# A change to a kernel

A Trainium2 kernel in Tile for eight cores. Each change is traced through the code before it is run; then its result is given, and at the end why.

## The inputs

From the reference program:

~~~python
kernel_name = 'mk_adj_preln_d2_adj_r2_608ef7'
_drawn_inputs = setup_float32
def setup_float32(seed: int=0):
    np.random.seed(seed)
    _w = jnp.asarray
    def _rec_inputs():
        import jax
        import jax.numpy as jnp
        _gk = jax.random.key(0)
        x = -0.0002928 + 1 * jax.random.normal(jax.random.fold_in(_gk, 1), (4096, 256), jnp.float32)
        _a = jax.random.bernoulli(jax.random.fold_in(_gk, 2), 0.000976562, (4096, 4096))
        _a = jnp.logical_or(_a, jnp.swapaxes(_a, -1, -2))
        _a = jnp.logical_or(_a, jnp.eye(4096, dtype=bool))
        _af = _a.astype(jnp.float32)
        adj = _af
        return (x, adj)
    x, adj = _rec_inputs()
    def _L0_gnn_setup():
        import jax, jax.numpy as jnp
        import numpy as np
        N = 4096
        D = 256
        L = 2
        NEG_SLOPE = 0.01
        def _gat_layer(x, W, adj):
            proj = x @ W
            Wh, Ws = jnp.split(proj, 2, axis=-1)
            scores = Wh @ Ws.T
            a = jax.nn.softmax(scores, axis=-1) * adj
            out = a @ Wh
            out = out + x
            return jax.nn.leaky_relu(out, NEG_SLOPE)
        key = jax.random.key(0)
        k1, k2, k3 = jax.random.split(key, 3)
        inputs = jax.random.normal(k1, (N, D), dtype=jnp.float32)
        adj = jax.random.randint(k2, (N, N), 0, 2).astype(jnp.float32)
        W_stack = jax.random.normal(k3, (L, D, 2 * D), dtype=jnp.float32) * (1.0 / np.sqrt(D))
        return {'inputs': inputs, 'adj': adj, 'W_stack': W_stack}
    _L0_gnn_all = _L0_gnn_setup()
    _L0_gnn_in = {k: v for k, v in _L0_gnn_all.items() if k in ('W_stack',)}
    del _L0_gnn_all
    def _L1_gnn_setup():
        import jax, jax.numpy as jnp
        import numpy as np
        N = 4096
        IN_C = 256
        OUT_C = 256
        key = jax.random.key(0)
        k1, k2, k3 = jax.random.split(key, 3)
        adj_matrix = jax.random.uniform(k1, (N, N), dtype=jnp.float32)
        x = jax.random.uniform(k2, (N, IN_C), dtype=jnp.float32)
        weight = jax.random.uniform(k3, (IN_C, OUT_C), dtype=jnp.float32) / 4 - 0.125
        return {'x': x, 'adj_matrix': adj_matrix, 'weight': weight}
    _L1_gnn_all = _L1_gnn_setup()
    _L1_gnn_in = {k: v for k, v in _L1_gnn_all.items() if k in ('weight',)}
    del _L1_gnn_all
    return {'x': x, 'adj': adj, 'L0_gnn_W_stack': _L0_gnn_in['W_stack'], 'L1_gnn_weight': _L1_gnn_in['weight']}
def setup_float32(seed=0):
    import zlib
    import numpy as np
    out = dict(_drawn_inputs(seed))
    spreads = {}
    factors = {'L0_gnn_W_stack': 3.848}
    for name, (base, spread) in spreads.items():
        noise = np.random.default_rng([zlib.crc32(name.encode()), seed]).standard_normal(out[name].shape)
        drawn = base * np.exp(spread * noise) if base else spread * noise
        out[name] = jnp.asarray(drawn.astype(out[name].dtype))
    for name, factor in factors.items():
        out[name] = (out[name] * factor).astype(out[name].dtype)
    return out
def setup_inputs():
    return {k: jnp.asarray(v).astype(jnp.bfloat16) for k, v in setup_float32(0).items()}
~~~

## The kernel

This version passes the check below.

~~~python
from contextlib import ExitStack
import concourse.bass as bass
import concourse.tile as tile
from concourse import mybir
from concourse.libnrt import PhysicalAddress, get_dma_mask_from_physical, logical_to_physical_core_id
BF = mybir.dt.bfloat16
HF = mybir.dt.float16
F32 = mybir.dt.float32
U32 = mybir.dt.uint32
AF = mybir.ActivationFunctionType
ALU = mybir.AluOpType
AX = mybir.AxisListType
ET = mybir.EngineType
N, D, R, T = 4096, 256, 8, 4
P = 128
EPS = 1e-5
SLOPE = 0.01
def input_shard_spec():
    rows = (("core_a", "core_b", "hbm"), None)
    return {"x": rows, "adj": rows}
def kernel(tc, ins, outs):
    nc = tc.nc
    out = outs[0]
    with ExitStack() as es_:
        pool = lambda name, bufs: es_.enter_context(tc.sbuf_pool(name=name, bufs=bufs))
        pspool = lambda name, bufs: es_.enter_context(tc.psum_pool(name=name, bufs=bufs))
        const, keep, work, ework = pool("const", 1), pool("keep", 1), pool("work", 2), pool("ework", 3)
        adjp, small, snd_p, hTp = pool("adjp", 4), pool("small", 3), pool("snd_p", 4), pool("hTp", 4)
        ep = pool("ep", 4)
        ps_s, ps_t, ps_o = pspool("ps_s", 4), pspool("ps_t", 2), pspool("ps_o", 2)
        kh = [[keep.tile([P, R, D], HF, name=f"kh{l}_{c}") for c in range(T)] for l in range(2)]
        ks = [[keep.tile([P, R, D], HF, name=f"ks{l}_{c}") for c in range(T)] for l in range(2)]
        gg = [keep.tile([P, R, D], HF, name=f"gg{c}") for c in range(T)]
        og = [kh[0][c][:].bitcast(BF) for c in range(T)]
        cc = es_.enter_context(tc.collective(
            replica_groups=[list(range(R))], shared_outs=[a[:] for a in (*kh[0], *kh[1], *ks[0], *ks[1], *gg)], sems=24,
        ))
        es_.enter_context(tc.manual_schedule(engines={ET.PE, ET.DVE, ET.Activation, ET.Pool, ET.SP}))
        nc.scalar.preload_act_table_set("natural_log_exp_and_others")
        x0 = keep.tile([P, T, D], BF, name="x0")
        xv = ins["x"].rearrange("(q p e) d -> p q e d", p=P, e=2)
        nc.sync.dma_start(out=x0[:, 0, :], in_=xv[:, 0, 0, :])
        wst = [const.tile([P, 2, 512], BF, name=f"wst{l}") for l in range(2)]
        wv = ins["L0_gnn_W_stack"].rearrange("l (k p) e -> l p k e", p=P)
        nc.sync.dma_start(out=wst[0][:], in_=wv[0])
        nc.sync.dma_start(out=x0[:, 1, :], in_=xv[:, 0, 1, :])
        nc.sync.dma_start(out=x0[:, 2:T, :], in_=xv[:, 1, :, :])
        adj = [None] * T
        def rows_of(t):
            return ins["adj"].rearrange("(q p e) n -> q e p n", p=P, e=2)[t // 2, t % 2]
        def load_adj(t, q=None, h=None):
            q = q or nc.gpsimd
            if h != 1:
                adj[t] = adjp.tile([P, N], BF, name="adj")
            src = rows_of(t)
            if h is None:
                q.dma_start(out=adj[t][:], in_=src)
                return
            cut = lambda a: a.rearrange("p (r h f) -> p r h f", r=R, h=2)[:, :, h, :]
            q.dma_start(out=cut(adj[t][:]), in_=cut(src))
        load_adj(0, nc.sync)
        zw = nc.const_aps.tensor(1.0, [P, 512], BF)
        ident = const.tile([P, P], BF, name="ident")
        nc.gpsimd.memset(ident[:], 0.0)
        nc.gpsimd.affine_select(
            out=ident[:], in_=ident[:], compare_op=ALU.not_equal, fill=1.0, base=0,
            pattern=[[-1, P]], channel_multiplier=1,
        )
        identh = const.tile([P, P], HF, name="identh")
        nc.vector.tensor_copy(identh[:], ident[:])
        identf = const.tile([P, P], F32, name="identf")
        nc.vector.tensor_copy(identf[:], ident[:])
        eps_t = const.tile([P, 1], F32, name="eps_t")
        nc.vector.memset(eps_t[:], EPS)
        warm = ps_o.tile([P, 512], F32, name="o")
        def keep_warm(k, w=512):
            for _ in range(k):
                nc.tensor.matmul(warm[:, 0:w], zw[:, 0:P], zw[:, 0:w], start=True, stop=True)
        keep_warm(7)
        at = [[keep.tile([P, R // 2, P, 2], BF, name=f"at{t}_{c}")[:] for c in range(T)] for t in range(T)]
        plain = (0,)
        pair = [gg[2 + q][:].bitcast(BF) for q in range(2)]
        resid = [[keep.tile([P, D], HF, name=f"res{t}") for t in range(T)]] * 2
        xr = [keep.tile([P, D], F32, name=f"xr{t}") for t in range(T)]
        qt = [[keep.tile([P, 2, P], HF, name=f"qt{t}") for t in range(T)]] * 2
        yown = [keep.tile([P, D], HF, name=f"yown{t}") for t in range(T)]
        fo = [y[:].bitcast(BF) for y in yown]
        dinv = keep.tile([P, T], F32, name="dinv")
        ldinv = keep.tile([P, T], F32, name="ldinv")
        deg = keep.tile([P, T], F32, name="deg")
        rdinv = keep.tile([P, T], F32, name="rdinv")
        def bcast(dst, src, sem):
            dst = dst if isinstance(dst, bass.AP) else dst[:]
            src = src if isinstance(src, bass.AP) else src[:]
            inc = cc.remote_dma_broadcast_einops(dst, src, remote_sem=cc.sems[sem], repeat="R p f -> S p R f")
            cc.wait_inc(cc.sems[sem], inc, acquire=[dst])
        def proj_a(l, t, early=0):
            tp = {0: ps_t, 1: ps_s, 2: ps_o}[early].tile([P, 2, P], HF, name=("tp", "s", "o")[early])
            for k in range(2):
                nc.tensor.transpose(tp[:, k, :], resid[l][t][:, k * P:(k + 1) * P], identh[:])
            hT = hTp.tile([P, 2, P], HF, name="hT")
            if l:
                nc.scalar.activation(out=hT[:], in_=tp[:], func=AF.Copy)
            else:
                nc.vector.tensor_copy(hT[:], tp[:])
            return hT
        def send_wh(l, t, snd):
            bcast(kh[l][t], snd[:, 0:D], 16 + l * T + t)
        def proj_b(l, t, hT, early=False):
            if early:
                pw, pj = (ps_s.tile([P, D], F32, name="s")[:] for _ in range(2))
            else:
                both = (ps_t if l else ps_o).tile([P, 512], F32, name="tp" if l else "o")
                pw, pj = both[:, D:], both[:, 0:D]
            snd = snd_p.tile([P, 512], HF, name="snd")
            for m in range(2):
                for k in range(2):
                    nc.tensor.matmul(
                        pw[:, m * P:(m + 1) * P], wst[l][:, k, D + m * P:D + (m + 1) * P], hT[:, k, :],
                        start=k == 0, stop=k == 1,
                    )
            if early:
                nc.scalar.activation(out=snd[:, D:], in_=pw, func=AF.Copy)
                bcast(ks[l][t], snd[:, D:], l * T + t)
            for k in range(2):
                nc.tensor.matmul(pj, hT[:, k, :], wst[l][:, k, 0:D], start=k == 0, stop=k == 1)
            if not early:
                nc.scalar.activation(out=snd[:, D:], in_=pw, func=AF.Copy)
                bcast(ks[l][t], snd[:, D:], l * T + t)
            nc.scalar.activation(out=snd[:, 0:D], in_=pj, func=AF.Copy)
            if not early:
                send_wh(l, t, snd)
            return snd
        def proj_c(l, t, snd):
            tq = ps_o.tile([P, 2, P], HF, name="o")
            for k in range(2):
                nc.tensor.transpose(tq[:, k, :], snd[:, k * P:(k + 1) * P], identh[:])
            nc.vector.tensor_copy(qt[l][t][:], tq[:])
        def by_rank(a, t):
            flat = a.rearrange("p k i h -> p (k i h)")
            return flat.rearrange("p (k h i) -> p k h i", h=2, i=P) if t in plain else a.rearrange("p k i h -> p k h i")
        def adj_tr(t, c, dve=False):
            tp = ps_t.tile([P, R, P], BF, name="tp")
            for r in range(R):
                o = r * 512 + c // 2 * 256 + c % 2
                nc.tensor.transpose(tp[:, r, :], adj[t][:, o:o + 2 * P - 1:2], ident[:])
            if dve:
                nc.vector.tensor_copy(by_rank(at[t][c], t), tp[:].rearrange("p (k h) i -> p k h i", h=2))
            else:
                nc.scalar.activation(
                    out=by_rank(at[t][c], t), in_=tp[:].rearrange("p (k h) i -> p k h i", h=2), func=AF.Copy
                )
        mv = small.tile([P, T, 2], F32, name="mv0")
        lv = small.tile([P, T], F32, name="lv0")
        sc = small.tile([P, T], F32, name="sc0")
        cent = [work.tile([P, D], F32, name="f32p" if t % 2 else "f32w") for t in range(T)]
        def ln_bn(t):
            bst = small.tile([P, 6], F32, name="ln_st")
            nc.vector.bn_stats(out=bst[:], in_=x0[:, t, :])
            nc.vector.bn_aggr(out=mv[:, t, :], in_=bst[:])
        def ln_rstd(a, b):
            nc.scalar.activation(out=lv[:, a:b], in_=mv[:, a:b, 1], func=AF.Ln, bias=eps_t[:])
            nc.scalar.activation(out=sc[:, a:b], in_=lv[:, a:b], func=AF.Exp, scale=-0.5)
        def ln_cent(t):
            nc.vector.tensor_scalar(
                out=cent[t][:], in0=x0[:, t, :], scalar1=mv[:, t, 0:1], scalar2=0.0, op0=ALU.subtract, op1=ALU.max
            )
        def ln_mul(t):
            nc.vector.tensor_scalar(out=resid[0][t][:], in0=cent[t][:], scalar1=sc[:, t:t + 1], scalar2=None, op0=ALU.mult)
        snds = []
        ln_bn(0)
        ln_rstd(0, 1)
        ln_cent(0)
        ln_mul(0)
        keep_warm(2, P)
        ln_bn(1)
        ln_rstd(1, 2)
        hT = proj_a(0, 0, True)
        keep_warm(4, P)
        snds.append(proj_b(0, 0, hT, True))
        ln_cent(1)
        ln_bn(2)
        ln_mul(1)
        keep_warm(2, P)
        ln_rstd(2, 3)
        hT = proj_a(0, 1, True)
        ln_cent(2)
        ln_bn(3)
        ln_mul(2)
        keep_warm(2, P)
        snds.append(proj_b(0, 1, hT, True))
        ln_rstd(3, 4)
        send_wh(0, 0, snds[0])
        load_adj(1, h=0)
        send_wh(0, 1, snds[1])
        proj_c(0, 0, snds[0])
        da = [keep.tile([P, D], F32, name=f"da{t}") for t in range(T - 1)]
        djunk = const.tile([P, 16, 64], BF, name="djunk")
        degq = keep.tile([P, 2, 4], F32, name="degq")
        dspread = keep.tile([P, 2, 4, 32], HF, name="dspread")
        ones = const.tile([P, 1], HF, name="ones")
        nc.gpsimd.memset(ones[:], 1.0)
        fold = const.tile([P, 32], F32, name="fold")
        nc.vector.reduce_sum(fold[:], ident[:].rearrange("p (b j) -> p j b", j=32), axis=AX.X)
        def degree_pool(t, b):
            a = da[t]
            nc.gpsimd.tensor_tensor(
                out=a[:], in0=adj[t][:, 0:D] if b == 1 else a[:], in1=adj[t][:, b * D:(b + 1) * D], op=ALU.add
            )
        def load_blocks(t):
            adj[t] = adjp.tile([P, N], BF, name="adj")
            blk = adj[t][:].rearrange("p (k a j) -> p k a j", a=4, j=64)
            src = rows_of(t).rearrange("(a i) (k b j) -> a b i k j", a=4, b=4, j=64)
            nc.gpsimd.memset(blk[0:32, 0, 0, 0:2], 0.0)
            for b in range(4):
                for a in range(4):
                    nc.sync.dma_start(out=blk[b * 32:(b + 1) * 32, :, a, :], in_=src[a, b])
        def block_tr(t, q, h):
            rs = slice(h * 4, h * 4 + 4)
            blk = adj[t][:].bitcast(U32).rearrange("p (r q f) -> p q r f", r=R, q=2)
            nc.vector.transpose(pair[q][:, rs].bitcast(U32), blk[:, q, rs, :])
            if h:
                view = pair[q].rearrange("p r (i e) -> p r i e", e=2)
                for e in range(2):
                    nc.gpsimd.tensor_copy(
                        at[t][2 * q + e],
                        view[:, :, :, e].rearrange("p (k h) i -> p k i h", h=2),
                    )
        def degree_q(t, a):
            src = adj[t][:].rearrange("p (k a j) -> p k a j", a=4, j=64)[:, :, a, :]
            nc.scalar.activation(out=djunk[:], in_=src, func=AF.Copy, accum_out=degq[:, t - 2, a:a + 1])
        def degree_sum(t):
            nc.scalar.activation(
                out=djunk[:, 0:4, :], in_=da[t][:].rearrange("p (a j) -> p a j", j=64), func=AF.Copy,
                accum_out=deg[:, t:t + 1],
            )
        def dinv_of(src, a, b):
            d1 = small.tile([P, T], F32, name="d1")
            nc.scalar.activation(out=d1[:, a:b], in_=src, func=AF.Ln, bias=1.0)
            nc.scalar.activation(out=dinv[:, a:b], in_=d1[:, a:b], func=AF.Exp, scale=-0.5)
            nc.scalar.activation(out=ldinv[:, a:b], in_=d1[:, a:b], func=AF.Copy, scale=-0.5)
            nc.scalar.activation(out=rdinv[:, a:b], in_=d1[:, a:b], func=AF.Exp, scale=0.5)
        def degree_spread():
            nc.vector.reduce_sum(degq[:, 0, :], da[2][:].rearrange("p (a j) -> p a j", a=4), axis=AX.X)
            for k in range(2):
                nc.vector.tensor_tensor(
                    out=dspread[:, k], in0=fold[:].unsqueeze(1).to_broadcast([P, 4, 32]),
                    in1=degq[:, k, :].unsqueeze(2).to_broadcast([P, 4, 32]), op=ALU.mult,
                )
        def degree_fin():
            pd = ps_o.tile([P, 2], F32, name="o")
            for k in range(2):
                nc.tensor.matmul(
                    pd[:, k:k + 1], dspread[:, k].rearrange("p a j -> p (a j)"), ones[:], start=True, stop=True
                )
            nc.vector.tensor_copy(deg[:, 2:T], pd[:])
            dinv_of(deg[:, 2:T], 2, T)
        order = ((0, 0), (0, 1), (1, 0), (1, 1), (0, 2), (1, 2), (0, 3), (2, 0), (1, 3), (2, 1), (2, 2), (2, 3))
        order2 = ((0, 0), (1, 0), (0, 1), (1, 1), (0, 2), (2, 0), (0, 3), (1, 2), (2, 1), (1, 3), (2, 2), (2, 3))
        items = [(l, *a) for l in range(2) for a in (*(order, order2)[l], *((3, c) for c in range(T)))]
        where = {it: [j for j in items if j[:2] == it[:2]].index(it) for it in items}
        viadma = (19, 21)
        starts = [[m for m in range(2, 8 * T) if m - (4 if m in viadma else 2) == n] for n in range(8 * T)]
        area = dict(i=0)
        ahead = (18,)
        scratch = {items[n]: nc.dram_tensor(f"scr{n}", (4, P, D), HF) for n in viadma}
        late = ((1, T - 1),)
        direct = ((0, T - 1), (1, T - 1))
        st = {}
        def s_stage(l, t, c, mid=None, pre=None):
            s = [ps_s.tile([P, 512], F32, name="s") for _ in range(2)]
            if (l, t) not in st:
                st[l, t] = dict(nm=keep.tile([P, T], F32, name=f"nm{l}{t}"), ls=keep.tile([P, 2 * T], F32, name=f"ls{l}{t}"), obs=[])
            d = st[l, t]
            i = where[l, t, c]
            nm = d["nm"]
            hm = small.tile([P, 2], F32, name="hm")
            for h in range(2):
                for k in range(2):
                    nc.tensor.matmul(
                        s[h][:], qt[l][t][:, k, :],
                        ks[l][c][:, h::2, k * P:(k + 1) * P], start=k == 0, stop=k == 1,
                    )
                nc.vector.reduce_max(hm[:, h:h + 1], s[h][:], axis=AX.X, negate=True)
                if mid and h == 0:
                    mid()
            nc.vector.tensor_tensor(out=nm[:, i:i + 1], in0=hm[:, 0:1], in1=hm[:, 1:2], op=ALU.min)
            if pre:
                pre()
            e = ep.tile([P, R // 2, P, 2], HF, name="e")
            moved = (l, t, c) in scratch
            ev = e[:].rearrange("p k i h -> p (k i h)")
            for h in range(2):
                eo, ei = by_rank(e[:], t)[:, :, h], s[h][:].rearrange("p (k i) -> p k i", i=P)
                if moved:
                    eo = ev.rearrange("p (b k j h) -> p k b j h", b=4, k=4, h=2)[:, :, :, :, h]
                    ei = s[h][:].rearrange("p (k b j) -> p k b j", b=4, k=4)
                nc.scalar.activation(
                    out=eo, in_=ei, func=AF.Exp, bias=nm[:, i:i + 1], accum_out=d["ls"][:, h * T + i:h * T + i + 1]
                )
            if moved:
                scr = scratch[l, t, c]
                nc.sync.dma_start(out=scr.ap().rearrange("b p x -> p b x"), in_=ev.rearrange("p (b x) -> p b x", b=4))
                if "t" not in area:
                    area["t"] = adjp.tile([P, N], BF, name="adj")[:].bitcast(HF).rearrange("p (s x) -> p s x", s=4)
                blk = area["t"][:, area["i"] % 3]
                area["i"] += 1
                nc.sync.dma_start(out=blk, in_=scr.ap().rearrange("b (i a) x -> (b i) (a x)", a=4))
                return blk
            return e
        def t_tr(e, t):
            tp = ps_t.tile([P, R // 2, P, 2], HF, name="tp")
            if t in plain:
                for r in sorted(range(R), key=lambda r: r % 2):
                    nc.tensor.transpose(by_rank(tp[:], t)[:, r // 2, r % 2], by_rank(e[:], t)[:, r // 2, r % 2], identh[:])
                return tp
            for k in range(R // 2):
                nc.tensor.transpose(
                    tp[:, k].rearrange("p i h -> p (i h)").bitcast(F32),
                    e[:, k].rearrange("p i h -> p (i h)").bitcast(F32), identf[:],
                )
            return tp
        def t_blocks(n):
            tr = area["t"][:, 3]
            nc.vector.transpose(
                tr.bitcast(U32).rearrange("p (k i a) -> p k a i", k=4, a=4),
                es.pop(n).bitcast(U32).rearrange("p (a k j) -> p k a j", a=4, k=4),
            )
            pts[n] = t_mul(*items[n], tr.rearrange("p (k i h) -> p k i h", k=4, h=2))
        def t_mul(l, t, c, tp):
            pt = ework.tile([P, R // 2, P, 2], HF, name="pt")
            nc.vector.tensor_tensor(out=pt[:], in0=tp if isinstance(tp, bass.AP) else tp[:], in1=at[t][c], op=ALU.mult)
            return pt
        def o_stage(l, t, c, pt):
            o = ps_o.tile([P, D], F32, name="o")
            for r in range(R):
                nc.tensor.matmul(o[:], by_rank(pt[:], t)[:, r // 2, r % 2], kh[l][c][:, r, :], start=r == 0, stop=r == R - 1)
            obs = st[l, t]["obs"]
            if len(obs) < T - 1 or (l, t) not in direct:
                ob = work.tile([P, D], F32, name=f"ob{len(obs)}")
                i = len(obs)
                scaled = "wl" in st[l, t] and (l, t) not in late
                st[l, t].setdefault("scaled", set()).update([i] * scaled)
                nc.scalar.activation(
                    out=ob[:], in_=o[:], func=AF.Copy, scale=st[l, t]["wl"][:, i:i + 1] if scaled else 1.0
                )
                obs.append(ob)
                return None
            return o
        def weights_a(l, t):
            d = st[l, t]
            d["nmin"] = small.tile([P, 1], F32, name="nmin")
            nc.vector.tensor_reduce(out=d["nmin"][:], in_=d["nm"][:], axis=AX.X, op=ALU.min)
            d["w"] = small.tile([P, 2, T], F32, name="w")
            for h in range(2):
                nc.scalar.activation(out=d["w"][:, h, :], in_=d["nm"][:], func=AF.Exp, scale=-1.0, bias=d["nmin"][:])
        def weights_b(l, t):
            d = st[l, t]
            junk = small.tile([P, 2 * T], F32, name="junk")
            lt = small.tile([P, 1], F32, name="lt")
            nc.vector.scalar_tensor_tensor(
                out=junk[:], in0=d["w"][:].rearrange("p h c -> p (h c)"), scalar=1.0, in1=d["ls"][:],
                op0=ALU.mult, op1=ALU.mult, accum_out=lt[:],
            )
            rl = small.tile([P, 1], F32, name="rl")
            nc.vector.reciprocal(rl[:], lt[:])
            wl = small.tile([P, T], F32, name="wl")
            nc.vector.tensor_scalar(out=wl[:], in0=d["w"][:, 0, :], scalar1=rl[:], scalar2=None, op0=ALU.mult)
            d["wl"] = wl
            d["acc"] = resid[l][t]
        def partial(l, t, i):
            d = st[l, t]
            na = hTp.tile([P, D], F32, name="acc")
            if (l, t) in late:
                nc.vector.scalar_tensor_tensor(
                    out=na[:], in0=d["obs"][i][:], scalar=d["wl"][:, i:i + 1], in1=d["acc"][:], op0=ALU.mult, op1=ALU.add
                )
            else:
                ob = d["obs"][i]
                if i not in d["scaled"]:
                    nc.gpsimd.tensor_scalar(
                        out=ob[:], in0=ob[:], scalar1=d["wl"][:, i:i + 1], scalar2=0.0, op0=ALU.mult, op1=ALU.add
                    )
                nc.gpsimd.tensor_tensor(out=na[:], in0=ob[:], in1=d["acc"][:], op=ALU.add)
            d["acc"] = na
        def finish(l, t, o):
            d = st[l, t]
            if o is None:
                pre = d["acc"]
            else:
                pre = work.tile([P, D], F32, name="f32p")
                nc.vector.scalar_tensor_tensor(
                    out=pre[:], in0=o[:], scalar=d["wl"][:, T - 1:T], in1=d["acc"][:], op0=ALU.mult, op1=ALU.add
                )
            if l == 0:
                nc.vector.scalar_tensor_tensor(out=resid[1][t][:], in0=pre[:], scalar=SLOPE, in1=pre[:], op0=ALU.mult, op1=ALU.max)
            else:
                d["pre"] = pre
        def finish_x(t):
            pre = st[1, t]["pre"]
            xo = work.tile([P, D], F32, name="f32w")
            if t == T - 1:
                nc.vector.scalar_tensor_tensor(out=xo[:], in0=pre[:], scalar=SLOPE, in1=pre[:], op0=ALU.mult, op1=ALU.max)
                nc.vector.tensor_tensor(out=xr[t][:], in0=xo[:], in1=x0[:, t, :], op=ALU.add)
            else:
                nc.scalar.activation(out=xo[:], in_=pre[:], func=AF.Relu, scale=1.0 - SLOPE)
                nc.gpsimd.tensor_scalar(out=pre[:], in0=pre[:], scalar1=SLOPE, scalar2=0.0, op0=ALU.mult, op1=ALU.add)
                nc.gpsimd.tensor_tensor(out=pre[:], in0=pre[:], in1=x0[:, t, :], op=ALU.add)
                nc.gpsimd.tensor_tensor(out=xr[t][:], in0=xo[:], in1=pre[:], op=ALU.add)
        def finish_f(t):
            d = st[1, t]
            bst = small.tile([P, 6], F32, name="ln_st")
            nc.vector.bn_stats(out=bst[:], in_=xr[t][:])
            mv = small.tile([P, 2], F32, name="g_mv")
            nc.vector.bn_aggr(out=mv[:], in_=bst[:])
            lv = small.tile([P, 1], F32, name="g_lv")
            nc.scalar.activation(out=lv[:], in_=mv[:, 1:2], func=AF.Ln, bias=eps_t[:])
            sc = small.tile([P, 1], F32, name="g_sc")
            nc.scalar.activation(out=sc[:], in_=lv[:], func=AF.Exp, scale=-0.5, bias=ldinv[:, t:t + 1])
            cen = work.tile([P, D], F32, name="f32w")
            nc.vector.tensor_scalar(
                out=cen[:], in0=xr[t][:], scalar1=mv[:, 0:1], scalar2=0.0, op0=ALU.subtract, op1=ALU.max
            )
            d["g"] = (cen, sc)
        def finish_g(t):
            cen, sc = st[1, t]["g"]
            g = work.tile([P, D], HF, name="g")
            nc.scalar.activation(out=g[:], in_=cen[:], func=AF.Copy, scale=sc[:])
            return g
        def y_a(t, g):
            tp = (ps_t if t else ps_o).tile([P, 2, P], HF, name="tp" if t else "o")
            for k in range(2):
                nc.tensor.transpose(tp[:, k, :], g[:, k * P:(k + 1) * P], identh[:])
            gT = hTp.tile([P, 2, P], HF, name="hT")
            if t == 1:
                nc.scalar.activation(out=gT[:], in_=tp[:], func=AF.Copy)
            else:
                nc.vector.tensor_copy(gT[:], tp[:])
            return gT
        def y_b(t, gT):
            py = ps_t.tile([P, D], F32, name="tp")
            for k in range(2):
                nc.tensor.matmul(py[:], gT[:, k, :], wg[:, k, :], start=k == 0, stop=k == 1)
            nc.scalar.activation(out=yown[t][:], in_=py[:], func=AF.Copy)
            bcast(gg[t], yown[t], 8 + t)
        last_of = {(l, t): max(n for n, i in enumerate(items) if i[:2] == (l, t)) for l in range(2) for t in range(T)}
        zt = [None] * T
        def own_term(t):
            w = wide[:, t, :]
            nc.vector.scalar_tensor_tensor(
                out=w, in0=xr[t][:], scalar=rdinv[:, t:t + 1], in1=yown[t][:], op0=ALU.mult, op1=ALU.add
            )
            return w
        def own_split(t):
            w = own_term(t)
            parts = [wide[:, 4, :].bitcast(BF)[:, k * D:(k + 1) * D] for k in range(2)]
            nc.vector.tensor_copy(parts[0], w)
            nc.vector.tensor_tensor(out=parts[1], in0=w, in1=parts[0], op=ALU.subtract)
            return parts
        def z_own(t, parts):
            for p in parts:
                nc.tensor.matmul(zt[t][:], ident[:], p, start=False, stop=False)
        done = {}
        def z_part(t, c, first=False):
            done[t] = done.get(t, 0) + 1
            for r in range(R):
                nc.tensor.matmul(
                    zt[t][:], by_rank(at[t][c], t)[:, r // 2, r % 2], gg[c][:, r, :], start=first and r == 0, stop=done[t] == T and r == R - 1
                )
        def z_fin(t, w=None):
            zx = zt[t]
            if w is not None:
                zx = work.tile([P, D], F32, name="f32p")
                nc.vector.tensor_tensor(out=zx[:], in0=zt[t][:], in1=w, op=ALU.add)
            nc.vector.scalar_tensor_tensor(
                out=fo[t], in0=zx[:], scalar=dinv[:, t:t + 1], in1=xr[t][:], op0=ALU.mult, op1=ALU.max
            )
        es, pts = {}, {}
        tps = {}
        def t_first(n):
            tps[n] = t_tr(es.pop(n), items[n][1])
        def t_last(n):
            pts[n] = t_mul(*items[n], tps.pop(n))
        def t_step(n):
            t_first(n)
            t_last(n)
        def between(n):
            if n == 1:
                adj_tr(1, 1)
            if n >= 2:
                if n not in viadma and n not in ahead:
                    t_first(n)
                run_stages("a")
        NI = len(items)
        adj_tr(0, 0, True)
        adj_tr(0, 1)
        hT = proj_a(0, 2, 2)
        es[0] = s_stage(*items[0], mid=lambda: proj_c(0, 1, snds[1]), pre=lambda: snds.append(proj_b(0, 2, hT)))
        ln_cent(3)
        ln_mul(3)
        es[1] = s_stage(*items[1], pre=lambda: adj_tr(0, 2))
        hT = proj_a(0, 3, 2)
        t_step(0)
        aq = [None, None, None, (0, 3), (1, 2), (1, 3)]
        dq = [(t, b) for t in (0, 1, 2) for b in range(1, N // D)]
        stages = []
        def run_stages(only=""):
            ready = [a for a in stages if not only or a[0] == only]
            stages[:] = [a for a in stages if only and a[0] != only]
            for kind, t_, arg in ready:
                if kind[0] == "w":
                    stages.append((kind[1:], t_, arg))
                elif kind == "l":
                    l_, t_ = t_
                    finish(l_, t_, None)
                    if l_:
                        finish_x(t_)
                    stages.append((("wa", "wwwf" if t_ == 0 else "wwwz")[l_], t_, None))
                elif kind == "a":
                    stages.append(("wb" if only else "b", t_, proj_a(1, t_)))
                elif kind == "b":
                    stages.append(("wc", t_, proj_b(1, t_, arg)))
                elif kind == "c":
                    proj_c(1, t_, arg)
                elif kind == "z":
                    continue
                elif kind == "f":
                    stages.append(("g", t_, finish_f(t_)))
                elif kind == "g":
                    stages.append(("wwwya", t_, finish_g(t_)))
                elif kind == "ya":
                    stages.append(("yb", t_, y_a(t_, arg)))
                else:
                    y_b(t_, arg)
        ends = {last_of[k]: k for k in last_of}
        for n in range(NI - 2):
            lt_prev, lt_cur, lt_next = ends.get(n - 1), ends.get(n), ends.get(n + 1)
            run_stages()
            if lt_next:
                weights_a(*lt_next)
            if lt_cur:
                weights_b(*lt_cur)
                partial(*lt_cur, 0)
                partial(*lt_cur, 1)
            if n < 2:
                if n == 1:
                    t_step(1)
                    o_stage(*items[0], pts.pop(0))
                    adj_tr(1, 0, True)
            if n in ahead:
                t_step(n)
            if not starts[n]:
                between(n)
            for i, m in enumerate(starts[n]):
                es[m] = s_stage(*items[m], pre=None if i else lambda: between(n))
            if n in viadma:
                t_blocks(n)
            if n >= 2 and n not in viadma and n not in ahead:
                t_last(n)
            run_stages()
            if n >= 2:
                o = o_stage(*items[n - 1], pts.pop(n - 1))
                if lt_cur:
                    partial(*lt_cur, T - 2)
                if o is not None:
                    finish(*lt_prev, o)
                    stages.append(("wa", lt_prev[1], None))
                elif lt_prev:
                    partial(*lt_prev, T - 1)
                    stages.append(("wl", lt_prev, None))
            if n == 0:
                snds.append(proj_b(0, 3, hT))
            if n == 1:
                load_adj(1, h=1)
                load_blocks(2)
                nc.gpsimd.dma_start(out=wst[1][:], in_=wv[1])
                wg = const.tile([P, 2, D], BF, name="wg")
                nc.gpsimd.dma_start(out=wg[:], in_=ins["L1_gnn_weight"].rearrange("(k p) e -> p k e", p=P))
                load_blocks(3)
            if n in (2, 3):
                proj_c(0, n, snds[n])
            if 1 < n < len(aq) and aq[n]:
                adj_tr(*aq[n], n % 2 == 0)
            for _ in range({6: 0, 7: 1, 8: 0, 9: 0, 10: 0, 11: 1, 12: 0, 14: 2}.get(n, 3)):
                if dq and n >= 2:
                    degree_pool(*dq.pop(0))
            for b in ((0, 1), (2,), (3,), (4,), (5,), (6,), (7,))[n - 6] if 6 <= n < 13 else ():
                block_tr(2 + b // 4, b // 2 % 2, b % 2)
            if n in (14, 17, 19, 21):
                degree_q(3, (14, 17, 19, 21).index(n))
            if n in (18, 20):
                degree_sum((n - 18) // 2)
            if n == 25:
                degree_spread()
            if n == 26:
                degree_fin()
            if n == 22:
                dinv_of(deg[:, 0:2], 0, 2)
        l3 = (1, T - 1)
        weights_a(*l3)
        t_step(NI - 2)
        finish_f(1)
        o_stage(*items[NI - 3], pts.pop(NI - 3))
        t_step(NI - 1)
        g1 = finish_g(1)
        weights_b(*l3)
        partial(*l3, 0)
        partial(*l3, 1)
        o_stage(*items[NI - 2], pts.pop(NI - 2))
        partial(*l3, 2)
        gT1 = y_a(1, g1)
        o = o_stage(*items[NI - 1], pts.pop(NI - 1))
        finish(*l3, o)
        finish_x(3)
        y_b(1, gT1)
        zt[0] = ps_s.tile([P, D], F32, name="s")
        z_part(0, 0, True)
        finish_f(3)
        for t in (1, 2, 3):
            zt[t] = ps_s.tile([P, D], F32, name="s")
        z_part(1, 0, True)
        g3 = finish_g(3)
        finish_f(2)
        z_part(2, 0, True)
        z_part(3, 0, True)
        gT3 = y_a(3, g3)
        g2 = finish_g(2)
        z_part(0, 1)
        y_b(3, gT3)
        gT2 = y_a(2, g2)
        z_part(1, 1)
        y_b(2, gT2)
        z_part(2, 1)
        z_part(3, 1)
        wide = adjp.tile([P, N], BF, name="adj")[:].bitcast(F32).rearrange("p (k d) -> p k d", d=D)
        own = own_split(3)
        ow = [own_term(t) for t in range(3)]
        z_part(0, 3)
        z_part(0, 2)
        z_fin(0, ow[0])
        z_own(3, own)
        z_part(1, 2)
        z_part(1, 3)
        z_fin(1, ow[1])
        z_part(2, 2)
        z_part(2, 3)
        z_fin(2, ow[2])
        z_part(3, 2)
        z_part(3, 3)
        z_fin(3)
        ov = out.rearrange("(r q p e) d -> q e p r d", r=R, p=P, e=2)
        for arm in tc.SwitchCoreId([ET.Pool, ET.SP], n=128):
            me = arm.logical % R
            home = arm.logical - me
            phys = [logical_to_physical_core_id(home + r, arm.node_id_4) for r in range(R)]
            masks = [get_dma_mask_from_physical(p, phys[0]) for p in phys]
            to = PhysicalAddress.from_phys(phys[0])
            if me:
                for t in range(T):
                    cc.remote_dma(
                        og[t][:, me, :], fo[t], remote_sem=cc.sems[12 + t],
                        pid=to.pnc, routing_id=to.rid, dma_engine_mask=masks[me],
                    )
                continue
            for t in (0, 1, 2):
                nc.sync.dma_start(out=ov[t // 2, t % 2, :, 0, :], in_=fo[t])
                if t == 2:
                    nc.sync.dma_start(out=ov[1, 1, :, 0, :], in_=fo[3])
                for u in ((t,), (t,), (2, 3))[t]:
                    cc.wait_inc(cc.sems[12 + u], sum(m.bit_count() for m in masks[1:]), acquire=[og[u][:, 1:, :]])
                    nc.sync.dma_start(out=ov[u // 2, u % 2, :, 1:, :], in_=og[u][:, 1:, :])
~~~

## The check

Each version is built for the chip and then run in the instruction-level simulator with its race detector on. The run must end, and the outputs must be finite and agree with the reference within bounds. A version can fail by a data race, a semaphore race, a deadlock, NaN or inf, wrong values, a read of memory that it has not written, or a refusal by the build. The simulator fills memory that was never written with NaN and refuses most reads of bytes that still belong to an earlier tile. Tile gives a tile its slot at its first write; tiles of one tag take their slots in the order in which the code first writes them, while other ready work may be reordered; a deadlock over slots is found when the kernel is built.

## Change 1, to the kernel above

~~~diff
--- before.py
+++ after.py
@@ -256,7 +256,7 @@
             nc.vector.tensor_copy(deg[:, 2:T], pd[:])
             dinv_of(deg[:, 2:T], 2, T)
         order = ((0, 0), (0, 1), (1, 0), (1, 1), (0, 2), (1, 2), (0, 3), (2, 0), (1, 3), (2, 1), (2, 2), (2, 3))
-        order2 = ((0, 0), (1, 0), (0, 1), (1, 1), (0, 2), (2, 0), (0, 3), (1, 2), (2, 1), (1, 3), (2, 2), (2, 3))
+        order2 = ((0, 0), (1, 0), (0, 1), (1, 1), (0, 2), (2, 0), (1, 2), (0, 3), (2, 1), (1, 3), (2, 2), (2, 3))
         items = [(l, *a) for l in range(2) for a in (*(order, order2)[l], *((3, c) for c in range(T)))]
         where = {it: [j for j in items if j[:2] == it[:2]].index(it) for it in items}
         viadma = (19, 21)
@@ -515,7 +515,7 @@
                     finish(l_, t_, None)
                     if l_:
                         finish_x(t_)
-                    stages.append((("wa", "wwwf" if t_ == 0 else "wwwz")[l_], t_, None))
+                    stages.append((("wa", "wwf" if t_ == 0 else "wwwz")[l_], t_, None))
                 elif kind == "a":
                     stages.append(("wb" if only else "b", t_, proj_a(1, t_)))
                 elif kind == "b":
@@ -527,7 +527,7 @@
                 elif kind == "f":
                     stages.append(("g", t_, finish_f(t_)))
                 elif kind == "g":
-                    stages.append(("wwwya", t_, finish_g(t_)))
+                    stages.append(("wwya", t_, finish_g(t_)))
                 elif kind == "ya":
                     stages.append(("yb", t_, y_a(t_, arg)))
                 else:
~~~

### Trace

1. Hunks.
   - `order2`: (0,3) and (1,2) trade places, so items[22] becomes (1,1,2) and items[23] becomes (1,0,3). `last_of[(1,0)]` moves from 22 to 23. Touched: tags `ob*`, `acc`, `w`, `wl`, `e`, `pt`.
   - `"wwwf"` to `"wwf"`: layer-1 row tile 0 waits one `run_stages` pass less before `finish_f(0)` (tags `f32w`, `g_*`).
   - `"wwwya"` to `"wwya"`: one pass less before `y_a(0)` (`ps_o`, `hT`, then `gg[0]` and semaphore 8).

2. Index tables. `viadma` 19 and 21 remain (1,1,1) and (1,2,0), and `ahead` 18 remains (1,0,1). `where` ranks within one row tile, and both tiles keep their order c=0,1,2,3. `by_rank` and `t_tr` select by t through `items[n]`, so item 22 now takes the F32-view path and item 23 the plain path, with `at[1][2]` and `at[0][3]` laid out to match.

3. Inputs of the moved items. `s_stage` for 22 runs at n=20 and reads `qt[1][1]` and `ks[1][2]`; items 17 and 20 read these earlier. Item 23 at n=21 reads `ks[1][3]`, one trip later than before. `o_stage` of 22 at n=23 reads `kh[1][2]`, already used by item 20. Each arrival wait precedes those reads.

4. Weights of (1,0). `weights_a` runs at n=22, when all four `nm` columns exist (items 16, 18, 20, 23; the last at n=21). At n=23 `weights_b` and partials 0, 1, 2 run; the obs come from `o_stage` at n=17, 19, 21. Item 23 is accumulated at n=24 with `"wl"` present, hence scaled, then partial 3. Tile (1,1) has obs at n=18, 20, 23 and partials at n=25; its last remains 25.

5. Are the two slots of each `ob` tag enough? The first three `ob0` tiles of layer 1 are first written by item 16 (n=17), item 17 (n=18) and item 21 (n=22). The third needs the first's slot. Before, `partial(1,0,0)` stood at the head of n=22, ahead of that write; now it stands at n=23, behind it. The Activation copy into the third `ob0` therefore waits for a Pool instruction written later.

6. Does that wait close a cycle? Pool's partial needs `wl` from VectorE's `weights_b`. That needs `w`, issued on Activation at the head of n=22, and `ls`, from exponentials at n≤21; both precede the stalled copy. VectorE work ahead of `weights_b` at n=22 is the `nmin` reduce of `weights_a`, the `reduce_max` pair and min, and `t_last(22)`; their PE and Activation sources also precede the copy.
   `dinv_of` at n=22 is behind the copy, but nothing in the chain reads it. Pool ahead of the partial has only `degree_pool` adds: the counts reach 43 of 45 by n=22, with no Activation source. `acc` slots come from layer 0, finished at n=16. No stage is pending at the start of n=23, since the last `proj_c`, `proj_c(1, 3)`, ran at the start of n=19. The chain advances without the copy, and then the slot is freed.

7. Could the builder still refuse? `manual_schedule` names five engines, and the lines do not show more than that. Slots are given at first write and other ready work may go on, so VectorE and Pool can reach the release. A strictly global order would block, but no printed line imposes one.

8. Other `ob` tags. `ob1`: third at n=25, first released at n=23. `ob2`: items 20, 22, 26 at n=21, 23, 27; first released at n=23. `ob3`: n=24 and 26. All are in time.

9. Stages of tile 0. `"wl"` is appended at n=24; start of 25 gives `l`; middle of 25 runs `finish` and `finish_x` and appends `"wwf"`; 26 strips both waits; start of 27 runs `finish_f(0)`; middle of 27 runs `finish_g(0)` and appends `"wwya"`; 28 strips both; start of 29 runs `y_a(0)`, middle `y_b(0)`. The loop ends at 29, so the `gg[0]` broadcast still precedes `z_part(0, 0, True)`. `ldinv[:, 0:1]` was written at n=22.

10. Slots around the stages. `f32w` first writes are now xo0 (25), cen0 (27), xo1 (27), xo2 (29); cen0's reader runs in the middle of 27. `acc`, four slots: before b3 at n=26, a3 is last read in the middle of 25; before c3 at n=28, b3 is last read in the middle of 27. Both are free.

11. Forecast. The riskiest point is the third `ob0` waiting on `partial(*lt_cur, 0)` one trip later; the chain `weights_b` to Pool closes it without the stalled engine. Broadcast order and semaphores are unchanged. A pass is expected, with a slot deadlock as the remaining risk.

Verdict before the run: it passes the check (chance of passing: 69 in 100).

### Result

The version passed the check.

## Why change 1 passed

A near version read memory that it had not written, or went out of bounds:

~~~text
concourse.bass_interp.WorkerFailure: Worker process crashed during simulation: 1 (exit code 1), 2 (exit code 1), 3 (exit code 1), 4 (exit code 1), 5 (exit code 1), 6 (exit code 1), 7 (exit code 1), 8 (exit code 1)
Worker 1 raised RuntimeError: Attempt to read data for sbuf tensor gg0_146 (id: 22) accessed memory that's uninitialized
(The other workers' errors are in this exception's `raised`, and on stderr.)
~~~

From that version to this one:

~~~diff
--- before.py
+++ after.py
@@ -516,5 +516,5 @@
                     if l_:
                         finish_x(t_)
-                    stages.append((("wa", "wwwf" if t_ == 0 else "wwwz")[l_], t_, None))
+                    stages.append((("wa", "wwf" if t_ == 0 else "wwwz")[l_], t_, None))
                 elif kind == "a":
                     stages.append(("wb" if only else "b", t_, proj_a(1, t_)))
@@ -528,5 +528,5 @@
                     stages.append(("g", t_, finish_f(t_)))
                 elif kind == "g":
-                    stages.append(("wwwya", t_, finish_g(t_)))
+                    stages.append(("wwya", t_, finish_g(t_)))
                 elif kind == "ya":
                     stages.append(("yb", t_, y_a(t_, arg)))
~~~

The weak point is the stage countdown: nothing calls `run_stages` after `for n in range(NI - 2)`, whose last trip is n=29.

`order2` puts (1,0,3) at index 23, so `"wl"` for tile 0 is appended at n=24 and `finish_x(0)` runs in the middle of n=25. With `"wwf"` and `"wwya"`, the start of 27 runs `finish_f(0)`, its middle `finish_g(0)`, the start of 29 `y_a(0)`, and the middle of 29 `y_b(0)`. That is the last pass of all, and `bcast(gg[t], yown[t], 8 + t)` is emitted there.

The near version keeps `"wwwf"` and `"wwwya"`. `finish_f(0)` slips to the middle of 27, `finish_g(0)` to the start of 28, and three waits use up the three passes left, the middle of 28 and the start and middle of 29. The stage ends as an unrun `"ya"`. No push fills `gg[0]`, and `z_part(0, 0, True)` reads it: the message names `gg0_146` as uninitialized.

Shortening only one string would leave `"yb"` unrun (by count, not run). The parent, with index 22 and the longer strings, also reaches `y_b(0)` in the middle of 29. The rule comes from the code and the message.

On a chip. No chip run of this version is shown, and a pass in the simulator leaves that open.

The trace in hindsight. The forecast was right, and step 9 decided it: its pass-by-pass count, ending "start of 29 runs `y_a(0)`, middle `y_b(0)`", is correct on recount. It noted that the loop ends at 29 but not that this leaves no pass of slack, and step 11 ranked the third `ob0` as the riskiest point instead.

Recounted: 43 of 45 degree adds by n=22; layer 1's first three `ob0` writes at n=17, 18 and 22; `acc` b3 at n=26 and c3 at n=28. Step 8's `ob3` list omits item 27's copy at n=28, which reuses a slot released at n=24, so its conclusion stands.

Step 7 rested on unprinted builder behaviour; the pass settles it: the third `ob0` waiting on the later Pool partial causes no refusal or deadlock.

To carry over. When an item that ends a tile moves later in a software-pipelined loop, count the tile's remaining deferred-stage passes up to the loop's last one, and confirm that the stage sending its data is emitted before the code after the loop reads it.
